# A change to a kernel

A Trainium2 kernel in raw Bass. Each change is traced through the code before it is run; then its result is given, and at the end why.

## The inputs

The reference program's inputs, by name, type and shape:

~~~text
x: float32 [32, 64, 128]
ctx_1024: float32 [32, 1601, 128]
mask_BxS2_bf1: bool [32, 1601]
L0_xattn_self_out_w: float32 [128, 128]
L0_xattn_self_out_b: float32 [128]
L0_xattn_cross_in_w: float32 [384, 128]
L0_xattn_cross_in_b: float32 [384]
L0_xattn_cross_out_w: float32 [128, 128]
L0_xattn_cross_out_b: float32 [128]
L0_xattn_ln1_g: float32 [128]
L0_xattn_ln1_b: float32 [128]
L0_xattn_ln2_g: float32 [128]
L0_xattn_ln2_b: float32 [128]
L0_xattn_ln3_g: float32 [128]
L0_xattn_ln3_b: float32 [128]
L0_xattn_ffn_w1: float32 [512, 128]
L0_xattn_ffn_b1: float32 [512]
L0_xattn_ffn_w2: float32 [128, 512]
L0_xattn_ffn_b2: float32 [128]
L0_attn_Wq: float32 [128, 128]
L0_attn_Wk: float32 [128, 128]
L0_attn_Wv: float32 [128, 128]
L0_attn_Wo: float32 [128, 128]
L0_attn_fmq_w: float32 [16, 16]
L0_attn_fmq_b: float32 [16]
L0_attn_fmk_w: float32 [16, 16]
L0_attn_fmk_b: float32 [16]
L0_attn_rms_w: float32 [16]
L0_ffn_Wr: float32 [128, 8]
L0_ffn_br: float32 [8]
L0_ffn_W1: float32 [8, 128, 192]
L0_ffn_b1: float32 [8, 192]
L0_ffn_W2: float32 [8, 192, 128]
L0_ffn_b2: float32 [8, 128]
L1_xattn_Wq: float32 [1024, 128]
L1_xattn_Wkv: float32 [2048, 128]
L1_xattn_Wout: float32 [128, 1024]
L1_xattn_b_out: float32 [128]
L1_attn_wq: float32 [128, 128]
L1_attn_bq: float32 [128]
L1_attn_wk: float32 [128, 128]
L1_attn_bk: float32 [128]
L1_attn_wv: float32 [128, 128]
L1_attn_bv: float32 [128]
L1_attn_wg: float32 [128, 128]
L1_attn_bg: float32 [128]
L1_attn_wo: float32 [128, 128]
L1_attn_bo: float32 [128]
L1_attn_wd: float32 [16, 128]
L1_attn_bd: float32 [16]
L1_attn_gamma: float32 [128]
L1_attn_beta: float32 [128]
L1_ffn_Wr: float32 [128, 8]
L1_ffn_br: float32 [8]
L1_ffn_W1: float32 [8, 128, 512]
L1_ffn_b1: float32 [8, 512]
L1_ffn_W2: float32 [8, 128, 512]
L1_ffn_b2: float32 [8, 512]
L1_ffn_W3: float32 [8, 512, 128]
L1_ffn_b3: float32 [8, 128]
~~~

## The kernel

This version passes the check below. Parts that the changes do not touch are left out, as marked.

~~~python
from contextlib import ExitStack
import numpy as np
import concourse.bass as bass
from concourse import mybir
P = 128
B, L, D = 32, 64, 128
S = 1601
PAIRS = B // 2
G = 4
GROUPS = PAIRS // G
H = 16
HD = D // H
HP = H // 2
LH = 8
LD = D // LH
XD = 64
# ... lines 17 to 19 left out
E = 8
# ... lines 21 to 23 left out
U1 = E * F1 // P
FT = F2 // P
# ... lines 26 to 32 left out
KL = S - (KT - 1) * P
F32 = mybir.dt.float32
BF16 = mybir.dt.bfloat16
F16 = mybir.dt.float16
U8 = mybir.dt.uint8
# ... lines 38 to 44 stand in the diff
        at[name] = (n, w)
        n += w
    return at, n
W_ITEMS = [("self_out", D), ("c_wq", 4 * P), ("c_wk", P), ("c_wv", D), ("c_out", D), ("ffn1", F0), ("ffn2", F0),
           ("l_wq", D), ("l_wk", D), ("l_wv", D), ("l_wo", D), ("l_fq", D), ("l_fk", D),
           ("r1", E), ("r2", E), ("m1_b1", U1), ("m2_b1", E * FT), ("m2_b2", E * FT),
           ("a_wq", D), ("a_wqT", D), ("a_wk", D), ("a_wkT", D), ("a_wv", D), ("a_wg", D), ("a_wd", H), ("a_wo", D),
           ("c_bq", 4), ("c_bk", 1), ("c_bv", 1), ("ffn_b1", F0 // P), ("l_bq", 1), ("l_bk", 1), ("ln1_gc", 1), ("ln1_bc", 1), ("c_out_bc", 1), ("ln2_gc", 1), ("ln2_bc", 1), ("ffn_b2c", 1), ("a_bq", 1), ("a_bk", 1)]
W_AT, W_N = layout(W_ITEMS)
R_ITEMS = [("self_out_b", D),
           ("ln3_g", D), ("ln3_b", D), ("rms", D), ("x_b", D), ("a_bv", D), ("a_bg", D),
           ("a_bd", H), ("a_bo", D), ("a_g", D), ("a_b", D), ("br1", E), ("br2", E)]
R_AT, R_N = layout(R_ITEMS)
C_ITEMS = [("ident", P), ("head8", H), ("head16", LH), ("stack", L), ("half", 2), ("avg64", P), ("avg512", P),
# ... lines 59 to 112 left out
class Stage:
    pass
def build(nc, A, out, stages=STAGES):
    ctx = ExitStack()
    with ctx:
        c = Shared()
        c.nc, c.A, c.out = nc, A, out
        c.sem = lambda name: ctx.enter_context(nc.semaphore(name))
        sb = lambda name, shape, dt=F32: ctx.enter_context(nc.sbuf_tensor(name, shape, dt))
        c.ps = ctx.enter_context(nc.psum_tensor("banks", [P, 8, 512], F32))
        c.w = sb("weights", [P, W_N])
        c.r = sb("rows", [P, R_N])
# ... lines 125 to 127 left out
        c.xT = sb("xT", [P, PAIRS + 1, D])
        c.o = sb("o", [P, PAIRS, D])
        c.fold = sb("fold", [P, H, D])
        c.foldv = sb("foldv", [P, H, D])
# ... lines 132 to 139 left out
        def W(name, a=0, b=None):
            s, n = W_AT[name]
            return c.w[:, s + a:s + (n if b is None else b)]
        def R(name):
            s, n = R_AT[name]
            return c.r[:, s:s + n]
        def C(name, a=0, b=None):
            s, n = C_AT[name]
            return c.c[:, s + a:s + (n if b is None else b)]
        c.W, c.R, c.C = W, R, C
# ... lines 150 to 156 stand in the diff
            left -= len(segment)
            sems = []
            def new_sem(name):
                sems.append(nc.alloc_semaphore(name=name))
                return sems[-1]
# ... lines 162 to 167 left out
def run_segment(c, parts, last):
    nc = c.nc
    before = []
    for m in parts:
        m.before, before = before, m.after
    with nc.Block() as block:
# ... lines 174 to 182 left out
        def _(sp):
            run("sp", sp)
            if last:
                for s, v in before:
                    sp.wait_ge(s, v)
                sp.dma_start(c.out.rearrange("(i b) l d -> (b l) i d", b=2), c.x[:]).then_inc(c.stored, 16)
                sp.wait_ge(c.stored, 16)
# ... lines 190 to 204 left out
    def f32(self, *shape):
        n = int(np.prod(shape))
        v = self.c.arena[:, self.at:self.at + n]
        self.at += n
        assert self.at <= self.c.ARENA, self.at
        if len(shape) > 1:
            names = "abcdef"[:len(shape)]
            v = v.rearrange(f"p ({' '.join(names)}) -> p {' '.join(names)}", **dict(zip(names[1:], shape[1:])))
        return v
# ... lines 214 to 228 left out
def spread(ap, n, axis=2):
    if axis == 2:
        return ap.unsqueeze(2).to_broadcast([P, ap.shape[1], n])
    return ap.unsqueeze(1).to_broadcast([P, n, ap.shape[1]])
def setup(c):
    A = c.A
    m = Stage()
    constant = c.sem("constants_set")
    def sp(eng):
        eng.dma_start(c.w[:], A["weights"]).then_inc(c.loaded, 16)
        eng.dma_start(c.r[:], A["rows"]).then_inc(c.loaded, 16)
        eng.dma_start(c.c[:], A["consts"]).then_inc(c.loaded, 16)
        eng.dma_start(c.x[:], A["x"].rearrange("(i b) l d -> (b l) i d", b=2)).then_inc(c.loaded, 16)
    def pool(eng):
        eng.memset(c.xT[:, PAIRS, :], 0.0).then_inc(constant, 1)
        eng.memset(c.one[:], 1.0).then_inc(constant, 1)
        eng.memset(c.dec[:], -5.0 * LN2).then_inc(constant, 1)
        eng.memset(c.eps[:], EPS).then_inc(constant, 1)
        eng.memset(c.power[:], -0.5).then_inc(constant, 1)
    m.engines = dict(sp=sp, pool=pool)
    m.after = [(c.loaded, 64), (constant, 5)]
    return m
def settle(c, dve):
    n = c.spared % 64
    dve.memset(c.spare[:, n:n + 1], 0.0)
    c.spared += 1
def wait_if(eng, sem, value):
    if value > 0:
        eng.wait_ge(sem, value)
class Norm:
    def __init__(self, c, k, name, affine=None):
        self.c, self.affine = c, affine
        self.stats = k.f32(G, 6)
        self.mv = k.f32(G, 2)
        self.rstd = k.f32(G, 1)
        self.s_stats, self.s_mv, self.s_rstd = (c.sem(f"{name}_{n}") for n in ("stats", "mean_var", "rstd"))
        self.log = k.f32(G)
        self.s_log = c.sem(f"{name}_log")
        self.ready = c.sem(f"{name}_ready")
        if affine:
            self.s_n, self.s_g = c.sem(f"{name}_normed"), c.sem(f"{name}_scaled")
    def dve(self, eng, g, src, dst, wait=None):
        for j in range(G):
            if wait:
                wait(j)
            eng.bn_stats(self.stats[:, j, :], src(j)).then_inc(self.s_stats, 1)
        for j in range(G):
            eng.wait_ge(self.s_stats, nth(g, j))
            settle(self.c, eng)
            eng.bn_aggr(self.mv[:, j, :], self.stats[:, j, :]).then_inc(self.s_mv, 1)
# ... lines 279 to 284 left out
        if self.affine:
            for j in range(G):
                eng.wait_ge(self.s_n, nth(g, j))
                eng.tensor_tensor(dst(j), dst(j), self.c.R(self.affine[0]), ALU.mult).then_inc(self.s_g, 1)
            for j in range(G):
                eng.wait_ge(self.s_g, nth(g, j))
                eng.tensor_tensor(dst(j), dst(j), self.c.R(self.affine[1]), ALU.add).then_inc(self.ready, 1)
    def act(self, eng, g):
        eng.wait_ge(self.s_mv, g * G + G)
        eng.activation(self.log, self.mv[:, :, 1], ACT.Ln, bias=self.c.eps[:, 0:1]).then_inc(self.s_log, 1)
        eng.wait_ge(self.s_log, g + 1)
        eng.activation(self.rstd[:, :, 0], self.log, ACT.Exp, scale=-0.5).then_inc(self.s_rstd, 1)
class Norms:
    def __init__(self, c, k, name):
        self.c = c
        self.stats, self.mv = k.f32(PAIRS, 6), k.f32(PAIRS, 2)
        self.var, self.rstd = k.f32(PAIRS), k.f32(PAIRS)
        self.s_stats, self.s_mv, self.s_var, self.s_rstd, self.ready = (
# ... lines 303 to 314 stand in the diff
            eng.wait_ge(self.s_mv, g * G + G)
            eng.tensor_tensor(self.var[:, r], self.mv[:, r, 1], self.c.eps[:].to_broadcast([P, G]), ALU.add).then_inc(self.s_var, 1)
            eng.wait_ge(self.s_var, g + 1)
            eng.tensor_tensor(self.rstd[:, r], self.var[:, r], self.c.power[:].to_broadcast([P, G]),
                              ALU.pow).then_inc(self.s_rstd, 1)
    def dve_apply(self, eng, g, src, dst):
        eng.wait_ge(self.s_rstd, g + 1)
        for i in range(g * G, g * G + G):
            eng.tensor_scalar(dst(i), src(i), self.mv[:, i, 0:1], self.rstd[:, i:i + 1], ALU.subtract,
                              ALU.mult).then_inc(self.ready, 1)
class Turn:
    def __init__(self, c, name):
        self.c = c
        self.ps, self.ready = c.sem(f"{name}_psum"), c.sem(f"{name}_ready")
    def pe(self, eng, g, src, bank, made):
        for j in range(G):
            eng.wait_ge(made, nth(g, j))
            eng.transpose(bank(j), src(j), self.c.C("ident")).then_inc(self.ps, 1)
    def act(self, eng, g, bank, dst, **kw):
        for j in range(G):
            eng.wait_ge(self.ps, nth(g, j))
            eng.activation(dst(j), bank(j), ACT.Identity if kw else ACT.Copy, **kw).then_inc(self.ready, 1)
class HeadMix:
    def __init__(self, c, k, name):
        self.c = c
        self.spread = k.f32(G, 2, H * L)
# ... lines 341 to 390 left out
    def act_turn(self, eng, g):
        c = self.c
        for j in range(G):
            eng.wait_ge(self.s_ptps, nth(g, j))
            eng.activation(self.pt[:, j, :].rearrange("p (x n) -> p x n", x=2), c.ps[:, 2 * j:2 * j + 2, :],
                           ACT.Copy).then_inc(self.s_pt, 1)
# ... lines 397 to 409 left out
def self_attention(c):
    m = Stage()
    k = Carver(c)
    N = PAIRS
    scale = D ** -0.5
    xn, on = c.o, c.y
# ... lines 416 to 422 left out
    stats, mv, var, rstd = k.f32(G, 6), k.f32(G, 2), k.f32(G), k.f32(G)
# ... lines 424 to 428 left out
    QUAD = (0, 2, 1, 3)
    LAST = N + 6
    def pe(eng):
        def scores(i, y):
            bank = 2 * (i % 2)
            at = slice(y * 4 * L, (y + 1) * 4 * L)
            if y == 0:
                wait_if(eng, s["marked"], i - 1)
                eng.wait_ge(s["xT"], i // G + 1)
# ... lines 438 to 446 left out
        def turn(i):
            wait_if(eng, s["probs"], i)
            if i == 0:
                eng.wait_ge(s["xT"], GROUPS)
# ... lines 451 to 458 left out
        def mix(i):
# ... lines 460 to 463 left out
            for n in range(HP):
                hp = 2 * QUAD[n // 2] + n % 2
# ... lines 466 to 575 left out
    def pool(eng):
        eng.memset(vals.rearrange("p i b h e d -> p (i b h e d)"), 0.0).then_inc(s["preset"], 1)
        eng.wait_ge(s["preset"], 1)
        for h2 in range(2):
            r = slice(h2 * L, (h2 + 1) * L)
            eng.memset(vals[r, :, :, :, h2, HD:HV].rearrange("p i b h d -> p (i b h) d"), 1.0).then_inc(s["preset"], 1)
        eng.wait_ge(s["preset"], 3)
        norms.pool(eng)
        for g in range(GROUPS):
            eng.wait_ge(s["mean_var"], 4 * g + 4)
            wait_if(eng, s["normed"], 4 * g)
            eng.tensor_tensor(var, mv[:, :, 1], c.eps[:].to_broadcast([P, G]), ALU.add).then_inc(s["var"], 1)
            eng.wait_ge(s["var"], g + 1)
            eng.tensor_tensor(rstd, var, c.power[:].to_broadcast([P, G]), ALU.pow).then_inc(s["rstd"], 1)
    def dve(eng):
# ... lines 591 to 593 left out
        def held(i, h):
# ... lines 595 to 618 left out
        def measure(g):
            eng.wait_ge(s["proj"], g + 1)
            for j in range(G):
                eng.bn_stats(stats[:, j, :], c.ps[:, 7, j * D:(j + 1) * D]).then_inc(s["stats"], 1)
            for j in range(G):
                eng.wait_ge(s["stats"], nth(g, j))
                settle(c, eng)
                eng.bn_aggr(mv[:, j, :], stats[:, j, :]).then_inc(s["mean_var"], 1)
# ... lines 627 to 644 left out
    m.engines = dict(pe=pe, dve=dve, act=act, pool=pool)
    m.after = [(s["yT"], GROUPS)]
    return m
def cross_attention_0(c):
# ... lines 649 to 658 left out
    qf, qt = k.f32(4, L), k.f32(4, L)
# ... lines 660 to 665 left out
    sem = lambda n: c.sem(f"x0_{n}")
# ... lines 667 to 671 left out
    q_ps, q_made, q_high, q_low, q_part, q_spread = (sem(f"q_{n}") for n in ("psum", "made", "high", "low", "part", "spread"))
# ... lines 673 to 677 left out
    o_ps, o_masked, s1_made, f_ps, f_rec, f_out = (sem(f"o_{n}") for n in (
        "psum", "masked", "summed", "final_psum", "recip", "out"))
    chunks = [(0, 512), (512, 1024), (1024, 1536), (1536, S)]
    UNITS = 4
    flat = lambda a: a.rearrange("p s q -> p (s q)")
    def later(i, v, by):
        return i + (v + by) // UNITS, (v + by) % UNITS
    def unit_no(i, v):
        return i * UNITS + v
# ... lines 687 to 689 left out
    def sp(eng):
# ... lines 691 to 721 left out
    def pool(eng):
# ... lines 723 to 731 left out
        def split_queries(i, b):
            n = i * 2 + b + 1
            eng.wait_ge(q_made, n)
            eng.tensor_tensor(flat(qhi), flat(qf), c.one[:].to_broadcast([P, 4 * L]), ALU.mult).then_inc(q_high, 1)
# ... lines 736 to 738 left out
            eng.tensor_tensor(qx, qf, qt, ALU.add).then_inc(q_part, 1)
# ... lines 740 to 754 left out
    def pe(eng):
        held = {}
        def take_bank7(until):
            if held["until"] is not None:
                eng.wait_ge(*held["until"])
            held["until"] = until
        def keys(i, b, n):
            take_bank7((k_copied, i * 8 + 4 * b + n + 1))
# ... lines 763 to 765 left out
            eng.matmul(c.ps[:, 7, 0:z - a], c.W("c_wk"), ctxT[:, b, a:z], start=True, stop=True).then_inc(k_ps, 1)
        def values(i, b, n):
            take_bank7((v_made, i * 8 + 4 * b + n + 1))
            for kt in range(4 * n, min(4 * n + 4, KT)):
                w = P if kt < KT - 1 else KL
                mm = eng.matmul(c.ps[0:w, 7, (kt % 4) * P:(kt % 4 + 1) * P], ctxT[:, b, kt * P:kt * P + w],
                                c.W("c_wv"), start=True, stop=True)
            mm.then_inc(v_ps, 1)
# ... lines 774 to 780 stand in the diff
            take_bank7((q4b_made, unit_no(i, v) + 1))
            eng.wait_ge(l_made, unit_no(i, v) + 1)
            for s2 in range(2):
                o = c.ps[:, 7, s2 * P:(s2 + 1) * P]
# ... lines 785 to 792 stand in the diff
                eng.matmul(c.ps[r, 7, at:at + L], c.C(a), s1, start=True, stop=False)
                mm = eng.matmul(c.ps[r, 7, at:at + L], c.C(b), om[:, 3, :], start=False, stop=True)
            mm.then_inc(f_ps, 1)
        def maxima(i, v, a):
            b, sh = v // 2, v % 2
            n = unit_no(i, v)
# ... lines 799 to 801 left out
            for rt in range(2):
                wait_if(eng, a_max, n * 14 + 2 * a + rt - 1)
                h = slice(rt * L, rt * L + L)
# ... lines 805 to 813 left out
        def scores(i, v, st):
            b, sh = v // 2, v % 2
            at = 7 * v + st
            if st == 0:
                eng.wait_ge(q4b_made, unit_no(i, v) + 1)
# ... lines 819 to 830 left out
        def mix(i, v, st):
# ... lines 832 to 834 left out
            if st == 0:
                wait_if(eng, o_masked, unit_no(i, v))
# ... lines 837 to 858 left out
        for a in range(STEPS):
            maxima(0, 0, a)
        queries(0, 1)
        shifts(0, 0)
        maxima(0, 1, 0)
        maxima(0, 1, 1)
        scores(0, 0, 0)
        scores(0, 0, 1)
        def body(i, more):
# ... lines 868 to 896 stand in the diff
        pairs(eng, body)
        final(PAIRS - 1, UNITS - 1)
    def dve(eng):
# ... lines 900 to 906 stand in the diff
            for rt in range(2):
                eng.wait_ge(a_ps, n * 14 + 2 * a + rt + 1)
                if a < 6:
                    o = mxp[:, v % 2, a // 3, rt, a % 3:a % 3 + 1]
                    s = c.ps[:, rt, :]
                else:
                    o = mxp[:, v % 2, :, rt, 3]
                    s = c.ps[:, rt, 0:2 * KL].rearrange("p (s n) -> p s n", n=KL)
                eng.tensor_reduce(o, s, AX, ALU.max).then_inc(a_max, 1)
        def spread_max(i, v):
            n = unit_no(i, v)
# ... lines 918 to 939 left out
        def final(i, v):
            n = unit_no(i, v)
            b, r = v // 2, slice(v % 2 * L, v % 2 * L + L)
            eng.wait_ge(f_ps, n + 1)
            eng.reciprocal(rd[r, :], c.ps[r, 7, L:2 * L]).then_inc(f_rec, 1)
            eng.wait_ge(f_rec, n + 1)
            eng.tensor_tensor(c.o[r, i, b * L:(b + 1) * L], c.ps[r, 7, 0:L], rd[r, :], ALU.mult).then_inc(f_out, 1)
        eng.tensor_copy(unit, c.C("ident")).then_inc(unit_made, 1)
# ... lines 948 to 955 left out
        queries(0, 1)
        add_shift(0, 0)
        maxima(0, 1, 0)
        maxima(0, 1, 1)
        def body(i, more):
            for v in range(UNITS):
                here = lambda by: more or v + by < UNITS
                old = i + v > 0
                for st in range(STEPS):
                    if st == 0 and old:
                        mask_mix(*later(i, v, -1))
                    if st < 5:
                        if here(1):
# ... lines 969 to 982 stand in the diff
    def act(eng):
        def keys(i, b, n):
            a, z = chunks[n]
            eng.wait_ge(k_ps, i * 8 + 4 * b + n + 1)
            wait_if(eng, k_split, i * 8 + 4 * b + n - 3)
            eng.activation(kf[:, a:z], c.ps[:, 7, 0:z - a], ACT.Identity, bias=c.W("c_bk")).then_inc(k_copied, 1)
        def values(i, b, n):
# ... lines 990 to 995 left out
            eng.activation(o, s, ACT.Copy).then_inc(v_made, 1)
        def exps(i, v, st):
# ... lines 998 to 1000 left out
            w, n = (P, 512) if st < STEPS - 1 else (KL, 256)
# ... lines 1002 to 1007 left out
        for n in range(4):
            keys(0, 1, n)
        def body(i, more):
            for v in range(UNITS):
# ... lines 1012 to 1019 stand in the diff
                        elif more:
                            keys(i + 1, v // 2, n)
        pairs(eng, body)
    m.engines = dict(sp=sp, pool=pool, pe=pe, dve=dve, act=act)
    m.after = [(f_out, PAIRS * UNITS)]
    return m
def rows(buf):
    return lambda j: buf[:, j, :]
def feed_forward(c):
    m = Stage()
    k = Carver(c)
# ... lines 1031 to 1034 left out
    stats, mv, var, rstd = k.f32(2, G, 6), k.f32(2, G, 2), k.f32(2, G), k.f32(2, G)
# ... lines 1036 to 1041 left out
    def pe(eng):
# ... lines 1043 to 1051 left out
        def turn(g):
# ... lines 1053 to 1085 left out
    def act(eng):
        def inputs(g):
            wait_if(eng, s["proj"], g - 1)
            eng.activation(oT[:, g % 2, :], grp(c.o, g), ACT.Identity, bias=c.W("c_bv")).then_inc(s["o_copied"], 1)
            eng.activation(xb[:, g % 2, :], grp(c.xT, g), ACT.Identity, bias=c.W("c_out_bc")).then_inc(s["xb"], 1)
        inputs(0)
        inputs(1)
        for g in range(GROUPS):
# ... lines 1094 to 1099 left out
            eng.activation(x2b[:, g % 2, :], x2T[:, g % 2, :], ACT.Identity, bias=c.W("ffn_b2c")).then_inc(s["x2b"], 1)
# ... lines 1101 to 1107 left out
    def pool(eng):
        def deviation(g, n, mv, var, rstd):
            eng.wait_ge(s["mean_var" + n], 4 * g + 4)
            eng.tensor_tensor(var[:, g % 2, :], mv[:, g % 2, :, 1], c.eps[:].to_broadcast([P, G]), ALU.add)\
               .then_inc(s["var" + n], 1)
            eng.wait_ge(s["var" + n], g + 1)
            eng.tensor_tensor(rstd[:, g % 2, :], var[:, g % 2, :], c.power[:].to_broadcast([P, G]), ALU.pow)\
               .then_inc(s["rstd" + n], 1)
        for g in range(GROUPS + 2):
            if g < GROUPS:
                deviation(g, "2", mv, var, rstd)
            if g >= 2:
                deviation(g - 2, "3", mv3, var3, rstd3)
    def dve(eng):
        def measure(g, bank, n, stats, mv):
            for j in range(G):
                eng.bn_stats(stats[:, g % 2, j, :], c.ps[:, bank, j * D:(j + 1) * D]).then_inc(s["stats" + n], 1)
            for j in range(G):
                eng.wait_ge(s["stats" + n], nth(g, j))
                settle(c, eng)
                eng.bn_aggr(mv[:, g % 2, j, :], stats[:, g % 2, j, :]).then_inc(s["mean_var" + n], 1)
# ... lines 1129 to 1156 left out
    m.engines = dict(pe=pe, dve=dve, act=act, pool=pool)
    m.after = [(s["x_ready"], GROUPS)]
    return m
def linear_attention(c):
    m = Stage()
    k = Carver(c)
    N = PAIRS
    xn, on = c.y, c.o
# ... lines 1165 to 1249 left out
    def act(eng):
        eng.wait_ge(s["fold_psum"], 1)
        eng.activation(wq, c.ps[:, 0, 0:D], ACT.Copy).then_inc(s["folded"], 1)
        eng.activation(wk, c.ps[:, 0, D:2 * D], ACT.Copy).then_inc(s["folded"], 1)
        eng.activation(nbk, c.W("l_bk"), ACT.Copy, scale=-1.0).then_inc(s["folded"], 1)
        for g in range(GROUPS):
            eng.wait_ge(s["turned"], g + 1)
            eng.activation(grp(c.xT, g), c.ps[:, 4 + g, :], ACT.Copy).then_inc(s["xT"], 1)
        eng.wait_ge(s["offsets"], 2)
        eng.wait_ge(s["folded"], 3)
# ... lines 1260 to 1270 left out
        eng.activation(lg, ss, ACT.Ln, scale=1.0 / LD, bias=c.eps[:, 0:1]).then_inc(s["logs"], 1)
        eng.wait_ge(s["logs"], 1)
        eng.activation(rr, lg, ACT.Exp, scale=-0.5).then_inc(s["rstd"], 1)
        for g in range(GROUPS):
            eng.wait_ge(s["oT_psum"], g + 1)
            eng.activation(oT[:, g, :], c.ps[:, g, :], ACT.Copy).then_inc(s["oT"], 1)
    def pool(eng):
        norms.pool(eng)
# ... lines 1279 to 1320 left out
    m.engines = dict(pe=pe, dve=dve, act=act, pool=pool)
    m.after = [(s["x_ready"], GROUPS)]
    return m
def mixture(c, layer):
# ... lines 1325 to 1327 left out
    N = PAIRS
    if layer == 1:
        w1, w2, w3 = k.f32(E * F1), None, k.f32(2 * E * D)
        units, bias, router, row = U1, "m1_b1", "r1", "br1"
        need = lambda e: [(3 * e // 2, 2 * e), (3 * e // 2 + 1, 2 * e + 1)]
    else:
        w1, w2, w3 = k.f32(E * F2), k.f32(E * F2), k.f32(E * FT * D)
        units, bias, router, row = E * FT, "m2_b1", "r2", "br2"
        need = lambda e: [(e * FT + f, e * FT + f) for f in range(FT)]
    bo = k.f32(G * D)
    xn = k.f32(N, D)
    stats, mv, var, rstd = k.f32(N, 6), k.f32(N, 2), k.f32(N), k.f32(N)
    lg, ex, sm, rs = k.f32(N, E), k.f32(N, E), k.f32(N), k.f32(N)
    NS = 6
    pr, rest, m8 = k.f32(N, E + NS), k.f32(N, E + NS), k.f32(N, 8)
    comb, combT = k.f32(N, E), k.f32(P)
    NH = 4
    hT = k.f32(NH, G * P)
    gate = k.f32(2, G * P) if layer == 2 else None
    names = ["w_loaded", "sentinels", "stats", "mean_var", "var", "rstd", "normed", "turned_psum", "xT", "logits", "biased",
# ... lines 1348 to 1353 stand in the diff
    def sp(eng):
# ... lines 1355 to 1360 stand in the diff
            for j in range(G):
                i = g * G + j
                eng.wait_ge(s["normed"], i + 1)
                mm = eng.transpose(c.ps[:, g, j * P:(j + 1) * P], xn[:, i, :], c.C("ident"))
            mm.then_inc(s["turned_psum"], 1)
        for g in range(GROUPS):
            eng.wait_ge(s["xT"], g + 1)
            for j in range(G):
                i = g * G + j
                mm = eng.matmul(c.ps[:, 6, i * E:(i + 1) * E], c.xT[:, i, :], c.W(router), start=True, stop=True)
        mm.then_inc(s["logits"], 1)
        eng.wait_ge(s["w_loaded"], 16 * nw)
        def hidden(g, u):
# ... lines 1374 to 1376 left out
            if layer == 1:
                eng.matmul(c.ps[:, n % 2, :], w1[:, w], xT(g), start=True, stop=True).then_inc(s["hidden_psum"], 1)
            else:
                bk = 2 * (n % 2)
                eng.matmul(c.ps[:, bk, :], w1[:, w], xT(g), start=True, stop=True)
                eng.matmul(c.ps[:, bk + 1, :], w2[:, w], xT(g), start=True, stop=True).then_inc(s["hidden_psum"], 1)
        def results(g, e):
            n = g * E + e
            wait_if(eng, s["out_added"], n - 1)
            eng.wait_ge(s["hidden"], g * units + need(e)[-1][0] + 1)
            for j in range(G):
                for x, (u, wo) in enumerate(need(e)):
                    mm = eng.matmul(c.ps[:, 4 + e % 2, j * P:(j + 1) * P], hT[:, (g * units + u) % NH, j * P:(j + 1) * P],
                                    w3[:, wo * D:(wo + 1) * D], start=x == 0, stop=x == len(need(e)) - 1)
            mm.then_inc(s["out_psum"], 1)
        def biases(g):
            if g == 0:
                eng.wait_ge(s["comb"], 1)
                eng.transpose(c.ps[:, 7, 0:P], comb.rearrange("p i e -> p (i e)"), c.C("ident")).then_inc(s["combT_psum"], 1)
                eng.wait_ge(s["combT"], 1)
            else:
# ... lines 1398 to 1403 stand in the diff
                while ahead < GROUPS * units and ahead <= g * units + need(e)[-1][0] + 1:
                    hidden(ahead // units, ahead % units)
                    ahead += 1
# ... lines 1407 to 1412 stand in the diff
            eng.wait_ge(s["out_psum"], v // units * E + last_use[v % units] + 1)
    def act(eng):
        for g in range(GROUPS):
            eng.wait_ge(s["turned_psum"], g + 1)
            eng.activation(xT(g), c.ps[:, g, :], ACT.Copy).then_inc(s["xT"], 1)
        eng.wait_ge(s["shifted"], 1)
        eng.activation(ex.rearrange("p i e -> p (i e)"), lg.rearrange("p i e -> p (i e)"), ACT.Exp).then_inc(s["exps"], 1)
# ... lines 1420 to 1427 stand in the diff
            if layer == 1:
                free_hidden(eng, n)
                eng.activation(hT[:, n % NH, :], c.ps[:, n % 2, :], ACT.Gelu, bias=c.W(bias, u, u + 1)).then_inc(s["hidden"], 1)
            else:
# ... lines 1432 to 1442 stand in the diff
            eng.bn_stats(stats[:, i, :], c.x[:, i, :]).then_inc(s["stats"], 1)
        for i in range(N):
            eng.wait_ge(s["stats"], i + 1)
            settle(c, eng)
            eng.bn_aggr(mv[:, i, :], stats[:, i, :]).then_inc(s["mean_var"], 1)
        eng.wait_ge(s["rstd"], 1)
        for i in range(N):
            eng.tensor_scalar(xn[:, i, :], c.x[:, i, :], mv[:, i, 0:1], rstd[:, i:i + 1], ALU.subtract,
                              ALU.mult).then_inc(s["normed"], 1)
        eng.wait_ge(s["logits"], 1)
        eng.tensor_tensor(lg, c.ps[:, 6, 0:N * E].rearrange("p (i e) -> p i e", e=E),
                          c.R(row).unsqueeze(1).to_broadcast([P, N, E]), ALU.add).then_inc(s["biased"], 1)
        eng.wait_ge(s["biased"], 1)
        if layer == 2:
            eng.tensor_copy(pr[:, :, 0:E], lg).then_inc(s["probs"], 1)
        eng.tensor_reduce(sm, lg, AX, ALU.max).then_inc(s["max"], 1)
        eng.wait_ge(s["max"], 1)
        eng.tensor_tensor(lg, lg, spread(sm, E), ALU.subtract).then_inc(s["shifted"], 1)
        eng.wait_ge(s["exps"], 1)
        if layer == 1:
# ... lines 1463 to 1466 left out
            eng.tensor_tensor(pr[:, :, 0:E], ex, spread(sm, E), ALU.mult).then_inc(s["probs"], 1)
# ... lines 1468 to 1482 left out
        else:
# ... lines 1484 to 1490 left out
            eng.tensor_tensor(comb, ex, spread(sm, E), ALU.mult).then_inc(s["comb"], 1)
        eng.wait_ge(s["comb"], 1)
        def results(g, e):
            n = g * E + e
            eng.wait_ge(s["out_psum"], n + 1)
            wait_if(eng, s["out_added"], n)
            if e == 2:
                eng.wait_ge(s["bias_added"], g + 1)
# ... lines 1499 to 1502 left out
                                                in1=x, op0=ALU.mult, op1=ALU.add)
            last.then_inc(s["out_added"], 1)
            if e == 1:
                eng.wait_ge(s["bias_psum"], g + 1)
# ... lines 1507 to 1512 stand in the diff
                    for f in range(FT):
                        n = g * units + e * FT + f
                        if f == 2 and n > 2:
                            results((n - FT) // units, e - 1 if e else E - 1)
                        eng.wait_ge(s["gate"], n + 1)
                        free_hidden(eng, n)
                        eng.scalar_tensor_tensor(out=hT[:, n % NH, :], in0=c.ps[:, 2 * (n % 2) + 1, :],
                                                 scalar=c.W("m2_b2", n % units, n % units + 1), in1=gate[:, n % 2, :],
# ... lines 1521 to 1574 stand in the diff
    T = HP
    TILES = B * T
    TOP = 2048.0
    k = Carver(c)
    ctxT = k.f32(S)
    ch, cl = k.bf16(2, S + 1), k.bf16(2, S + 1)
    qf = c.y[:].rearrange("p (b i) d -> p b (i d)", b=2)
# ... lines 1582 to 1596 left out
    sem = lambda n: c.sem(f"x1_{n}")
# ... lines 1598 to 1601 left out
    peaked, floored, inverse, units, diag_made = (sem(n) for n in ("ctx_peak", "peak_floored", "peak_inverse", "ctx_unit",
# ... lines 1603 to 1608 left out
    t_ps, t_high, t_low = sem("turned_psum"), sem("turned_high"), sem("turned_low")
    mixed, u_made = sem("mixed_pair"), sem("mix_copied")
    bias_ready, y_ps, recips, y_added = sem("bias_ready"), sem("y_psum"), sem("recips"), sem("y_added")
    f_ps, out_made = sem("out_psum"), sem("out_made")
# ... lines 1613 to 1618 left out
    def sp(eng):
        n = (KT - 1) * P
        eng.wait_ge(padded, 1)
        for bt in range(B):
            b = bt % 2
            if bt > 0:
                eng.wait_ge(ctx_split, bt)
                eng.wait_ge(peaked, bt)
            eng.dma_start(ctxT, c.A["ctxT"][bt]).then_inc(ctxT_loaded, 16)
            wait_if(eng, hidden, bt - 1)
            eng.dma_start(mrow8[:, b, 0:S], c.A["mask"][bt:bt + 1, :].to_broadcast([P, S])).then_inc(mask_loaded[b], 16)
            wait_if(eng, n_split, bt)
            eng.dma_start(ctxn[:, 0:KT - 1, :], c.A["ctx"][bt, 0:n, :].rearrange("(t p) d -> p t d", p=P)).then_inc(ctx_loaded, 16)
            eng.dma_start(ctxn[0:KL, KT - 1, :], c.A["ctx"][bt, n:S, :]).then_inc(ctx_loaded, 16)
    def pool(eng):
# ... lines 1634 to 1636 left out
        for bt in range(B):
# ... lines 1638 to 1647 left out
            eng.tensor_tensor(qh[:, b, :], qf[:, b, :], one(H * L), ALU.mult).then_inc(q_high, 1)
            eng.wait_ge(q_high, bt + 1)
            eng.tensor_tensor(ql[:, b, :], qf[:, b, :], qh[:, b, :], ALU.subtract).then_inc(q_split, 1)
            eng.wait_ge(ctx_loaded, bt * 32 + 32)
            eng.wait_ge(row_made, bt + 1)
            eng.tensor_tensor(ctxn, ctxn, spread(row, KT, axis=1), ALU.mult).then_inc(n_scaled, 1)
# ... lines 1654 to 1658 left out
    def pe(eng):
        small = {"until": None}
        def take_bank6(until):
            if small["until"] is not None:
                eng.wait_ge(*small["until"])
            small["until"] = until
        def scores(g, half):
            b, hp = g // T % 2, g % T
# ... lines 1667 to 1678 left out
        def turn(g, gr):
# ... lines 1680 to 1702 left out
        def queries(i, x):
            take_bank6((q_made, i * 4 + x + 1))
            for h in range(4):
                mm = eng.matmul(c.ps[:, 6, h * P:(h + 1) * P], c.fold[:, 4 * x + h, :], c.xT[:, i, :], start=True, stop=True)
            mm.then_inc(q_ps, 1)
# ... lines 1708 to 1720 left out
        def final(bt):
            b = bt % 2
            take_bank6((out_made, bt + 1))
            mm = eng.matmul(c.ps[b * L:(b + 1) * L, 6, 0:D], c.C("stack"), acc[:, b, :], start=True, stop=True)
            mm.then_inc(f_ps, 1)
# ... lines 1726 to 1732 left out
        for g in range(TILES + LATE):
            bt, hp = g // T, g % T
# ... lines 1735 to 1764 left out
    def dve(eng):
# ... lines 1766 to 1770 left out
        def maxima(g, half):
            a, z = halves[half]
            eng.wait_ge(scored[half], g + 1)
            if half == 0:
                wait_if(eng, t_ps, 4 * (g - 3))
                if g % T == 0:
                    eng.wait_ge(hidden, g // T + 1)
            src = c.ps[:, 2 * half:2 * half + 2, :].rearrange("p x n -> p (x n)")[:, 0:z - a]
            settle(c, eng)
            eng.tensor_tensor_reduce(out=sm[:, g % 4, a:z], in0=src, in1=hide[:, g // T % 2, a:z], scale=1.0,
                                     scalar=-BIG, op0=ALU.add, op1=ALU.max,
                                     accum_out=mx[:, g % 4, half:half + 1]).then_inc(taken[half], 1)
            if half == 1:
                eng.wait_ge(taken[0], g + 1)
                eng.wait_ge(taken[1], g + 1)
                eng.tensor_scalar(nmx[:, g % 4, :], mx[:, g % 4, 0:1], mx[:, g % 4, 1:2], -scale, ALU.max,
                                  ALU.mult).then_inc(shift, 1)
# ... lines 1788 to 1799 left out
            eng.tensor_scalar(diag, c.C("ident"), per_peak, TOP, ALU.mult, ALU.mult).then_inc(diag_made, 1)
        def project(t):
            bt, hp = t // T, t % T
# ... lines 1803 to 1817 left out
        def final(bt):
            b = bt % 2
            x = c.x[b * L:(b + 1) * L, bt // 2, :]
            eng.wait_ge(f_ps, bt + 1)
            eng.tensor_tensor(x, c.ps[b * L:(b + 1) * L, 6, 0:D], x, ALU.add).then_inc(out_made, 1)
# ... lines 1823 to 1827 left out
        for g in range(TILES + LATE):
            bt, hp = g // T, g % T
# ... lines 1830 to 1847 left out
    def act(eng):
# ... lines 1849 to 1852 left out
        def exp(g):
            b, hp = g // T % 2, g % T
# ... lines 1855 to 1864 left out
        def queries(i, x):
            eng.wait_ge(q_ps, i * 4 + x + 1)
            wait_if(eng, q_split, i * 2)
            o = qf.rearrange("p b (h q) -> p h b q", q=L)[:, 4 * x:4 * x + 4]
            eng.activation(o, c.ps[:, 6, :].rearrange("p (h b q) -> p h b q", b=2, q=L), ACT.Copy).then_inc(q_made, 1)
# ... lines 1870 to 1878 left out
        for g in range(TILES + LATE):
            bt, hp = g // T, g % T
# ... lines 1881 to 1894 left out
    m.engines = dict(sp=sp, pool=pool, pe=pe, dve=dve, act=act)
    m.after = [(out_made, B)]
    return m
def rotary_attention(c):
    m = Stage()
    k = Carver(c)
    N = PAIRS
    xn, qT, gate, on = c.fold, c.foldv, c.y, c.o
# ... lines 1903 to 1924 left out
    QUAD = (0, 2, 1, 3)
# ... lines 1926 to 1928 left out
    def pe(eng):
# ... lines 1930 to 2001 left out
        def turn(i):
# ... lines 2003 to 2010 left out
        def mix(i):
# ... lines 2012 to 2015 left out
            for n in range(HP):
                hp = 2 * QUAD[n // 2] + n % 2
# ... lines 2018 to 2103 left out
        eng.activation(flat, flat, ACT.Identity, bias=c.one[:, 0:1]).then_inc(s["decay_e1"], 1)
# ... lines 2105 to 2107 left out
        eng.activation(flat, flat, ACT.Exp, scale=-8.0 * LN2, bias=c.dec[:, 0:1]).then_inc(s["decay_x"], 1)
        eng.wait_ge(s["decay_x"], 1)
        eng.activation(flat, flat, ACT.Ln, scale=-1.0, bias=c.one[:, 0:1]).then_inc(s["decay"], 1)
# ... lines 2111 to 2137 left out
    def pool(eng):
        eng.memset(vals.rearrange("p i b h e d -> p (i b h e d)"), 0.0).then_inc(s["preset"], 1)
        eng.wait_ge(s["preset"], 1)
        for h2 in range(2):
            r = slice(h2 * L, (h2 + 1) * L)
            eng.memset(vals[r, :, :, :, h2, HD:HV].rearrange("p i b h d -> p (i b h) d"), 1.0).then_inc(s["preset"], 1)
        eng.wait_ge(s["preset"], 3)
        norms.pool(eng)
        def distances(i):
            eng.wait_ge(s["decay"], 1)
            wait_if(eng, s["scores"], i - 1)
            for x in range(2):
                eng.tensor_tensor(heads(dd[:, i % 2, x * 512:(x + 1) * 512], LH), spread(c.C("dist"), LH, 1),
                                  spread(dk[:, i, x * LH:(x + 1) * LH], L), ALU.mult).then_inc(s["dist"], 1)
        for i in range(N):
            distances(i)
# ... lines 2154 to 2237 left out
    m.engines = dict(pe=pe, dve=dve, act=act, pool=pool)
    m.after = [(s["x_ready"], GROUPS)]
    return m
def mixture_1(c):
    return mixture(c, 2)
_INS = ["x", "ctxT", "ctx", "mask", "weights", "rows", "consts", "m1w1", "m1w2", "m1bo", "m2w1", "m2w2", "m2w3", "m2bo", "xw"]
def kernel(**inputs):
# ... lines 2245 to 2284 left out
    w = dict(self_out=v["L0_xattn_self_out_w"].T, c_wq=wq, c_wk=ciw[D + kq].T, c_wv=ciw[2 * D:].T,
# ... lines 2286 to 2293 left out
             c_bq=bq, c_bk=col(cib[D + kq]), c_bv=col(cib[2 * D:]), ffn_b1=rows_of(v["L0_xattn_ffn_b1"].reshape(-1, 1)),
# ... lines 2295 to 2304 left out
    a = dict(
# ... lines 2306 to 2308 left out
        rows=_np.broadcast_to(_np.concatenate([row(v[r[n]], width) for n, width in R_ITEMS])[None], (P, R_N)),
# ... lines 2310 to 2314 left out
        xw=_np.concatenate([rows_of(t) for t in (v["L1_xattn_Wq"], v["L1_xattn_Wkv"][:H * XD], v["L1_xattn_Wkv"][H * XD:],
# ... lines 2316 to 2327 left out
~~~

## The check

Each version is built for the chip and then run in the instruction-level simulator with its race detector on. The run must end, and the outputs must be finite and agree with the reference within bounds. A version can fail by a data race, a semaphore race, a deadlock, NaN or inf, wrong values, a read of memory that it has not written, or a refusal by the build. The simulator fills memory that was never written with NaN and refuses most reads of bytes that still belong to an earlier tile.

## Change 1, to the kernel above

~~~diff
--- before.py
+++ after.py
@@ -38,7 +38,7 @@
 ALU = mybir.AluOpType
 ACT = mybir.ActivationFunctionType
 AX = mybir.AxisListType.X
-STAGES = 9
+STAGES = 8
 def layout(items):
     at, n = {}, 0
     for name, w in items:
@@ -150,7 +150,7 @@
         c.loaded = ctx.enter_context(nc.semaphore("inputs_loaded"))
         c.stored = ctx.enter_context(nc.semaphore("output_stored"))
         segments = [[setup, self_attention, cross_attention_0, feed_forward, linear_attention],
-                    [mixture_0, queries_1], [cross_attention_1], [rotary_attention, mixture_1]]
+                    [mixture_0], [cross_attention_1], [rotary_attention, mixture_1]]
         left = stages + 1
         for n, segment in enumerate(segments):
             segment = segment[:left]
@@ -303,12 +303,14 @@
             c.sem(f"{name}_{n}") for n in ("stats", "mean_var", "var", "rstd", "normed"))
     def dve_stats(self, eng, src):
         for g in range(GROUPS):
-            for i in range(g * G, g * G + G):
-                eng.bn_stats(self.stats[:, i, :], src(i)).then_inc(self.s_stats, 1)
-            for i in range(g * G, g * G + G):
-                eng.wait_ge(self.s_stats, i + 1)
-                settle(self.c, eng)
-                eng.bn_aggr(self.mv[:, i, :], self.stats[:, i, :]).then_inc(self.s_mv, 1)
+            self.dve_measure(eng, g, src)
+    def dve_measure(self, eng, g, src):
+        for i in range(g * G, g * G + G):
+            eng.bn_stats(self.stats[:, i, :], src(i)).then_inc(self.s_stats, 1)
+        for i in range(g * G, g * G + G):
+            eng.wait_ge(self.s_stats, i + 1)
+            settle(self.c, eng)
+            eng.bn_aggr(self.mv[:, i, :], self.stats[:, i, :]).then_inc(self.s_mv, 1)
     def pool(self, eng):
         for g in range(GROUPS):
             r = slice(g * G, g * G + G)
@@ -774,7 +776,7 @@
         def queries(i, b):
             take_bank7((q_made, i * 2 + b + 1))
             for s in range(4):
-                mm = eng.matmul(c.ps[:, 7, s * L:(s + 1) * L], c.W("c_wq", s * P, (s + 1) * P),
+                mm = eng.matmul(c.ps[:, 7, 2 * P + s * L:2 * P + (s + 1) * L], c.W("c_wq", s * P, (s + 1) * P),
                                 c.xT[:, i, b * L:(b + 1) * L], start=True, stop=True)
             mm.then_inc(q_ps, 1)
         def shifts(i, v):
@@ -785,8 +787,11 @@
                 eng.matmul(o, lt[:, s2, :], unit, start=True, stop=False)
                 mm = eng.matmul(o, unit, q4a[:, v // 2, 2 * (v % 2) + s2, :], start=False, stop=True)
             mm.then_inc(m_ps, 1)
-        def final(i, v):
-            take_bank7((f_out, unit_no(i, v) + 1))
+        def final(i, v, alone=True):
+            if alone:
+                take_bank7((f_out, unit_no(i, v) + 1))
+            else:
+                held["until"] = (f_out, unit_no(i, v) + 1)
             eng.wait_ge(s1_made, unit_no(i, v) + 1)
             r = slice(v % 2 * L, v % 2 * L + L)
             for at, a, b in ((0, "num_a", "num_b"), (L, "den_a", "den_b")):
@@ -868,29 +873,32 @@
             for v in range(UNITS):
                 b = v // 2
                 here = lambda by: more or v + by < UNITS
+                asks = v % 2 == 1 and more
                 for st in range(STEPS):
                     if st < 5:
                         if here(1):
                             maxima(*later(i, v, 1), st + 2)
-                    elif here(2):
-                        maxima(*later(i, v, 2), st - 5)
-                    if st < 4:
-                        n = st
+                    elif st == 5 and here(2):
+                        maxima(*later(i, v, 2), 0)
+                    if st == 2:
+                        if asks:
+                            queries(i + 1, v // 2)
+                        if i + v > 0:
+                            final(*later(i, v, -1), alone=not asks)
+                    elif st < 5:
+                        n = st - (st > 2)
                         if v % 2 == 0:
                             if here(2):
                                 values(*((i, 1) if v == 0 else (i + 1, 0)), n)
                         elif more:
                             keys(i + 1, v // 2, n)
-                    elif st == 4:
-                        if i + v > 0:
-                            final(*later(i, v, -1))
-                    elif st == 6 and v % 2 == 1 and more:
-                        queries(i + 1, v // 2)
                     mix(i, v, st)
                     if st < 5:
                         scores(i, v, st + 2)
                     if st == 5 and here(1):
                         shifts(*later(i, v, 1))
+                    if st == 6 and here(2):
+                        maxima(*later(i, v, 2), 1)
                 if here(1):
                     scores(*later(i, v, 1), 0)
                     scores(*later(i, v, 1), 1)
@@ -900,7 +908,7 @@
         def queries(i, b):
             eng.wait_ge(q_ps, i * 2 + b + 1)
             wait_if(eng, q_spread, i * 4 + 2 * b)
-            eng.tensor_tensor(qf, c.ps[:, 7, 0:4 * L].rearrange("p (s q) -> p s q", q=L), spread(c.W("c_bq"), L),
+            eng.tensor_tensor(qf, c.ps[:, 7, 2 * P:2 * P + 4 * L].rearrange("p (s q) -> p s q", q=L), spread(c.W("c_bq"), L),
                               ALU.add).then_inc(q_made, 1)
         def maxima(i, v, a):
             n = unit_no(i, v)
@@ -969,14 +977,15 @@
                             maxima(*later(i, v, 1), st + 2)
                     elif here(2):
                         maxima(*later(i, v, 2), st - 5)
+                    if st == 2 and v % 2 == 1 and more:
+                        eng.wait_ge(f_ps, unit_no(i, v))
+                        queries(i + 1, v // 2)
+                    if st == 2 and old:
+                        final(*later(i, v, -1))
                     if st == 4 and here(1):
                         spread_max(*later(i, v, 1))
-                    if st == 4 and old:
-                        final(*later(i, v, -1))
                     if st == 5 and here(1):
                         add_shift(*later(i, v, 1))
-                    if st == 6 and v % 2 == 1 and more:
-                        queries(i + 1, v // 2)
         pairs(eng, body)
         mask_mix(PAIRS - 1, UNITS - 1)
         final(PAIRS - 1, UNITS - 1)
@@ -1012,8 +1021,8 @@
                 here = lambda by: more or v + by < UNITS
                 for st in range(STEPS):
                     exps(i, v, st)
-                    if 1 <= st < 5:
-                        n = st - 1
+                    if st in (1, 2, 4, 5):
+                        n = st - 1 - (st > 3)
                         if v % 2 == 0:
                             if here(2):
                                 values(*((i, 1) if v == 0 else (i + 1, 0)), n)
@@ -1348,6 +1357,10 @@
              "max", "shifted", "exps", "sums", "recips", "probs", "top8", "marked", "chosen", "comb", "combT_psum", "combT",
              "bias_psum", "bias_added", "hidden_psum", "gate", "hidden", "out_psum", "out_added"]
     s = {n: c.sem(f"{nm}_{n}") for n in names}
+    if layer == 1:
+        xw = k.f32(4, HP * D)
+        q_norms = Norms(c, k, "q1")
+        q = {n: c.sem(f"q1_{n}") for n in ("w_loaded", "fold_psum", "folded", "turned_psum", "xT")}
     A = c.A
     last_use = {u: e for e in range(E) for u, _ in need(e)}
     xT = lambda g: c.xT[:, g * G:(g + 1) * G, :].rearrange("p i d -> p (i d)")
@@ -1355,6 +1368,8 @@
         for w, name in (((w1, "m1w1"), (w3, "m1w2"), (bo, "m1bo")) if layer == 1 else
                         ((w1, "m2w1"), (w2, "m2w2"), (w3, "m2w3"), (bo, "m2bo"))):
             eng.dma_start(w, A[name]).then_inc(s["w_loaded"], 16)
+        if layer == 1:
+            eng.dma_start(xw.rearrange("p a n -> p (a n)"), A["xw"]).then_inc(q["w_loaded"], 16)
     nw = 3 if layer == 1 else 4
     def pe(eng):
         for g in range(GROUPS):
@@ -1398,6 +1413,26 @@
                 eng.wait_ge(s["bias_added"], g)
             r = slice(g * G * E, (g + 1) * G * E)
             eng.matmul(c.ps[:, 6, :], combT[r, :], bo[r, :], start=True, stop=True).then_inc(s["bias_psum"], 1)
+        def fold(f):
+            a, t = f // 4, f % 4
+            if f == 0:
+                eng.wait_ge(q["w_loaded"], 16)
+            wait_if(eng, q["folded"], f)
+            for x in range(2):
+                hp = 2 * t + x
+                for h2 in range(2):
+                    r = slice(h2 * XD, (h2 + 1) * XD)
+                    mm = eng.matmul(c.ps[:, 2 + h2, x * D:(x + 1) * D], xw[r, 2 * a, hp * D:(hp + 1) * D],
+                                    xw[r, 2 * a + 1, hp * D:(hp + 1) * D], start=True, stop=True)
+            mm.then_inc(q["fold_psum"], 1)
+        def turn_queries(g):
+            eng.wait_ge(q["folded"], 8)
+            wait_if(eng, q["xT"], g - 1)
+            for j in range(G):
+                i = g * G + j
+                eng.wait_ge(q_norms.ready, i + 1)
+                mm = eng.transpose(c.ps[:, 2 + g % 2, j * P:(j + 1) * P], xn[:, i, :], c.C("ident"))
+            mm.then_inc(q["turned_psum"], 1)
         ahead = 0
         for g in range(GROUPS):
             for e in range(E):
@@ -1407,6 +1442,12 @@
                 results(g, e)
                 if e == 1:
                     biases(g)
+                if layer == 1 and g == 0:
+                    fold(e)
+                if layer == 1 and g > 0 and e == 6:
+                    turn_queries(g - 1)
+        if layer == 1:
+            turn_queries(GROUPS - 1)
     def free_hidden(eng, n):
         v = n - NH
         if v >= 0:
@@ -1420,8 +1461,22 @@
         def weights():
             eng.wait_ge(s["combT_psum"], 1)
             eng.activation(combT, c.ps[:, 7, 0:P], ACT.Copy).then_inc(s["combT"], 1)
+        def fold(f):
+            dst = (c.fold, c.foldv)[f // 4]
+            t = f % 4
+            eng.wait_ge(q["fold_psum"], f + 1)
+            eng.activation(dst[:, 4 * t:4 * t + 4, :].rearrange("p (x h) d -> p h x d", h=2),
+                           c.ps[:, 2:4, 0:2 * D].rearrange("p h (x d) -> p h x d", x=2), ACT.Copy).then_inc(q["folded"], 1)
+        def turn_queries(g):
+            eng.wait_ge(q["turned_psum"], g + 1)
+            eng.activation(xT(g), c.ps[:, 2 + g % 2, :], ACT.Copy).then_inc(q["xT"], 1)
+        folds = {(need(e)[-1][0] + 3): e for e in range(E)}
         for n in range(GROUPS * units):
             u = n % units
+            if layer == 1 and n in folds:
+                fold(folds[n])
+            if layer == 1 and n >= units and n % units == units - 1 and n // units > 0:
+                turn_queries(n // units - 1)
             if n == need(1)[-1][0] + 2:
                 weights()
             eng.wait_ge(s["hidden_psum"], n + 1)
@@ -1432,11 +1487,15 @@
                 wait_if(eng, s["hidden"], n - 1)
                 eng.activation(gate[:, n % 2, :], c.ps[:, 2 * (n % 2), :], ACT.Silu,
                                bias=c.W(bias, u, u + 1)).then_inc(s["gate"], 1)
+        if layer == 1:
+            turn_queries(GROUPS - 1)
     def pool(eng):
         eng.wait_ge(s["mean_var"], N)
         eng.tensor_tensor(var, mv[:, :, 1], c.eps[:].to_broadcast([P, N]), ALU.add).then_inc(s["var"], 1)
         eng.wait_ge(s["var"], 1)
         eng.tensor_tensor(rstd, var, c.power[:].to_broadcast([P, N]), ALU.pow).then_inc(s["rstd"], 1)
+        if layer == 1:
+            q_norms.pool(eng)
     def dve(eng):
         eng.memset(pr[:, :, E:E + NS], BIG).then_inc(s["sentinels"], 1)
         for i in range(N):
@@ -1507,6 +1566,9 @@
                 eng.wait_ge(s["out_added"], n + 1)
                 x = c.x[:, g * G:(g + 1) * G, :].rearrange("p i d -> p (i d)")
                 eng.tensor_tensor(x, c.ps[:, 6, :], x, ALU.add).then_inc(s["bias_added"], 1)
+        def measure(g):
+            eng.wait_ge(s["out_added"], g * E + E)
+            q_norms.dve_measure(eng, g, lambda i: c.x[:, i, :])
         for g in range(GROUPS):
             for e in range(E):
                 if layer == 2:
@@ -1521,54 +1583,21 @@
                                                  op0=ALU.add, op1=ALU.mult).then_inc(s["hidden"], 1)
                 else:
                     results(g, e)
+                    if g > 0 and e == 2:
+                        measure(g - 1)
+                    if g > 0 and e == 5:
+                        eng.wait_ge(s["turned_psum"], GROUPS)
+                        q_norms.dve_apply(eng, g - 1, lambda i: c.x[:, i, :], lambda i: xn[:, i, :])
+        if layer == 1:
+            measure(GROUPS - 1)
+            q_norms.dve_apply(eng, GROUPS - 1, lambda i: c.x[:, i, :], lambda i: xn[:, i, :])
         if layer == 2:
             results(GROUPS - 1, E - 1)
     m.engines = dict(sp=sp, pe=pe, dve=dve, act=act, pool=pool)
-    m.after = [(s["out_added"], GROUPS * E), (s["bias_added"], GROUPS)]
+    m.after = [(s["out_added"], GROUPS * E), (s["bias_added"], GROUPS)] + ([(q["xT"], GROUPS)] if layer == 1 else [])
     return m
 def mixture_0(c):
     return mixture(c, 1)
-def queries_1(c):
-    m = Stage()
-    k = Carver(c)
-    w = k.f32(4, HP * D)
-    xn = k.f32(G, D)
-    pre, turn = Norm(c, k, "q1_pre"), Turn(c, "q1_xT")
-    s = {n: c.sem(f"q1_{n}") for n in ("w_loaded", "fold_psum", "folded")}
-    def sp(eng):
-        eng.dma_start(w.rearrange("p a n -> p (a n)"), c.A["xw"]).then_inc(s["w_loaded"], 16)
-    def pe(eng):
-        eng.wait_ge(s["w_loaded"], 16)
-        for a in range(2):
-            if a == 1:
-                eng.wait_ge(s["folded"], 4)
-            for q in range(4):
-                for h2 in range(2):
-                    r = slice(h2 * XD, (h2 + 1) * XD)
-                    for x in range(2):
-                        hp = 2 * q + x
-                        mm = eng.matmul(c.ps[:, 2 * q + h2, x * D:(x + 1) * D], w[r, 2 * a, hp * D:(hp + 1) * D],
-                                        w[r, 2 * a + 1, hp * D:(hp + 1) * D], start=True, stop=True)
-                mm.then_inc(s["fold_psum"], 1)
-        eng.wait_ge(s["folded"], 8)
-        for g in range(GROUPS):
-            turn.pe(eng, g, rows(xn), lambda j: c.ps[:, 2 * j, 0:P], pre.ready)
-    def act(eng):
-        for a, dst in ((0, c.fold), (1, c.foldv)):
-            for q in range(4):
-                eng.wait_ge(s["fold_psum"], 4 * a + q + 1)
-                eng.activation(dst[:, 4 * q:4 * q + 4, :].rearrange("p (x h) d -> p h x d", h=2),
-                               c.ps[:, 2 * q:2 * q + 2, 0:2 * D].rearrange("p h (x d) -> p h x d", x=2),
-                               ACT.Copy).then_inc(s["folded"], 1)
-        for g in range(GROUPS):
-            pre.act(eng, g)
-            turn.act(eng, g, lambda j: c.ps[:, 2 * j, 0:P], lambda j: c.xT[:, g * G + j, :])
-    def dve(eng):
-        for g in range(GROUPS):
-            pre.dve(eng, g, lambda j: c.x[:, g * G + j, :], rows(xn), wait=lambda j: wait_if(eng, turn.ready, g * G))
-    m.engines = dict(sp=sp, pe=pe, dve=dve, act=act)
-    m.after = [(turn.ready, PAIRS), (s["folded"], 8)]
-    return m
 def cross_attention_1(c):
     m = Stage()
     scale = XD ** -0.5
~~~

### Trace

1. Hunks in order.
 - STAGES 9 to 8; `queries_1` leaves the segment list.
 - `Norms.dve_stats` is split to expose `dve_measure`.
 - cross_attention_0 PE: `queries` moves to bank 7 columns 256..511; `final` gains `alone`; the body reorders bank 7 users and `maxima`.
 - cross_attention_0 DVE: new query offset; `final` and `queries` at st 2.
 - cross_attention_0 ACT: keys/values at st 1, 2, 4, 5.
 - mixture: `xw` (4096 floats), `q_norms` and five semaphores for layer 1; sp, pe, act, pool and dve gain fold, turn and norm work on banks 2 and 3; `m.after` gains `q["xT"]`.
 - `queries_1` is removed.

2. Stage count. `left = stages + 1` is 9, and the segments hold 5 + 1 + 1 + 2 = 9 stages, so none is cut off.

3. `dve_measure` is the old loop body. For g=0 it waits for 1..4 and for g=3 for 13..16; `dve_stats` still calls it for every g.

4. Bank 7 shared by `queries` and `final`. Does PE write the bank while DVE reads it? At (0,1), st 2, PE takes the bank, writes columns 256..511 and increments q_ps. `final(0,0,alone=False)` then writes columns 0..127 without waiting for q_made. DVE at the same point does `eng.wait_ge(f_ps, unit_no(i, v))`, which is f_ps >= 1, and `final(0,0)` gives exactly that. For (3,1) it is 13 and `final(3,0)` is unit 12, giving 13. The query read therefore starts after both writers.

5. Do start flags in `final` harm the queries? The Trainium skill's PSUM page says first_mm clears bits, not data, and the query groups are closed. The values stay. `final`'s two groups close one after the other.

6. Who protects the bank afterwards? `held["until"]` becomes f_out. DVE issues the query read before `final`, whose last instruction increments f_out, and the DVE queue is strict FIFO. The next tenant waits for f_out, so both reads are behind it. With `asks` true, v is odd, so i+v > 0 always holds and `final` always follows.

7. Tenant order. PE: n0 at st 0, n1 at st 1, queries/final at st 2, n2 at st 3, n3 at st 4, shifts at st 5. From `n = st - (st > 2)`: 0, 1, 2, 3. ACT from `st - 1 - (st > 3)` at 1, 2, 4, 5: 0, 1, 2, 3. Can it jam? PE n3 at st 4 waits for ACT n2 after exps(4); PE has issued scores step 5 and mix(3). Shifts at st 5 wait for ACT n3 after exps(5), and mix(5) is already issued. PE n2 at st 3 waits for DVE `final` at st 2, behind maxima step 4, which PE issued first. No cycle among the printed lines.

8. Maxima order: PE step 0 of unit+2 at st 5, step 1 at st 6 after mix. DVE reads step 0 at st 5 and step 1 at st 6 in the same sequence, so the a_ps and a_max counts match. For v=2 the target is (i+1,0), whose queries are issued at (i,1).

9. Moving queries from st 6 to st 2 weakens any order that was only implied by q_ps. Who still reads q4a slot 0 at (i,1), st 2? `shifts(i,1)` was at (i,0) st 5 and maxima(i,1) ended at (i,0) st 4, both before. Scores wait for q4b_made, but their operands, pool's write waits and the place of s1_made are left out. This is a residue, not a finding.

10. Mixture space. `need` for layer 1 ends at unit 11, so U1 is 12, F1 is 192, and w1 + w3 + xw = 1536 + 2048 + 4096 = 7680 floats, plus 160. Layer 2 has a branch `f == 2`, so FT >= 3 and its three weights take at least 9216, plus gate. Layer 1 stays smaller.

11. Fold on PE. Banks 2 and 3 last held the xn transposes; PE waited for xT 4 before logits. Row halves: h2=0 writes bank 2 and h2=1 writes bank 3, so two row tiles never meet in a bank. `wait_if(folded, f)` protects reuse. The ACT destination 4t + 2x + h matches the old layout, with hp = 2t + x.

12. Fold schedule. `need(e)[-1][0]` is 1,2,4,5,7,8,10,11, so ACT folds at n = 4,5,7,8,10,11,13,14. PE fold(1) needs ACT to finish n=3; at e=1 PE has issued hidden through 3. Fold(4) needs n=7 finished; issued through 8. Fold(7) needs n=12 finished; `ahead` runs through 12 across the group. free_hidden(12) wants the last use of unit 8, e=5, which is done. At n=4 ACT does fold(0), then weights(); PE fold(0) precedes biases(0), so this does not lock.

13. Turn schedule. PE at g=1, e=6 waits for ready 4; DVE applies group 0 after results(1,5), whose out_psum came earlier on PE. ACT turns at n=23, 35, 47. PE results(1,6) needs hidden count 23, that is n=22 finished, which ACT has done before blocking at n=23. The last turn, g=3, follows both loops and waits for xT >= 2, given at n=35.

14. Does ACT overwrite c.xT under a reader? At n=23 it writes group 0, and all hidden(0, .) products are already consumed through hidden_psum. At n=47 it writes group 2. Group 3 is written after n=47 itself. Clean.

15. xn is rewritten by DVE. Its first readers are the PE transposes; DVE has `eng.wait_ge(s["turned_psum"], GROUPS)` before the first apply. PE turns wait for `q_norms.ready`, i+1.

16. c.x and statistics. measure(0) waits for out_added 8, and bias_added was required at e=2, so the sum is complete. Pool waits for s_mv 4, 8, 12, 16 after its first rstd; apply waits for s_rstd g+1. measure(3) waits for 32. The pool norms use eps and the same pow form as elsewhere.

17. Removed waits. The old after-list had folded 8; now xT 4 implies it, since PE turns wait for folded 8 and ACT is FIFO. Names `q1_stats`.. and `q1_w_loaded`.. do not coincide. Transposes at banks 2 and 3 alternate with `xT, g - 1`.

18. Weighing: no printed line yields a fault. The riskiest new access is `final` writing bank 7 beside unread queries, closed by DVE's `eng.wait_ge(f_ps, unit_no(i, v))`. What remains is the hidden pool order and q4a protection in cross_attention_0; a race there would be the likeliest failure. The forecast is a pass.

Verdict before the run: it passes the check (chance of passing: 80 in 100).

### Result

The version passed the check. It also gave the right result on a Trainium2 chip.

## Why change 1 passed

A near version failed with a data race:

~~~text
PsumBankConflict: PSUM bank conflict (core 0): DVE READ(banks) and the earlier PE WRITE(banks) both use PSUM bank 7, partitions 0-31, and nothing orders them: the earlier instruction is PE instruction #974 and engine DVE is only synchronized with PE instructions through #970.
Prior Instruction I-2291 :  PE Matmult out=[dt.float32@banks_set+3648:[[4096, 64], [1, 64]]] in=[dt.float32@arena_set+22677:[[33000, 128], [1, 64]], dt.float32@consts_set+942:[[1908, 128], [1, 64]]] start_tensor_calc=False stop_tensor_calc=True tile_size=(128, 64) tile_position=(0, 0)  update:S[x0_o_final_psum]++1
[cut]
~~~

From that version to this one:

~~~diff
--- before.py
+++ after.py
@@ -979,4 +979,5 @@
                         maxima(*later(i, v, 2), st - 5)
                     if st == 2 and v % 2 == 1 and more:
+                        eng.wait_ge(f_ps, unit_no(i, v))
                         queries(i + 1, v // 2)
                     if st == 2 and old:
~~~

The easiest place to break was bank 7 in `cross_attention_0`. At `st == 2` with `asks` true, PE runs `queries(i + 1, v // 2)`, which increments `q_ps`. It then runs `final(..., alone=False)`, which sets `held["until"]` without waiting for the query reader. So `q_ps` does not cover the later writes to columns 0 to 127. DVE reads columns 256 to 511 on all 128 partitions. `final` writes the same bank on partitions 0 to 63 here, so the two share quadrants.

`eng.wait_ge(f_ps, unit_no(i, v))` stands before DVE's `queries`. At (0,1) it asks for 1, which `final(0,0)` gives; at (3,1) it asks for 13, which unit 12 gives. Afterwards the next tenant waits for `f_out`, which DVE raises after its query read on an in-order queue.

The near version differs by that line alone. Its message names PE #974, a Matmult that updates `x0_o_final_psum` and writes at `banks_set+3648`, which is bank 7 column 64. DVE was synchronized only through #970. The message does not print the DVE reader, but the missing line stands directly before `queries`, whose `tensor_tensor` reads bank 7 after waiting, of PE's semaphores, only for `q_ps`, while DVE's `final` waits for `f_ps` itself.

The deciding rule, that disjoint columns of one bank and quadrant still conflict across engines, comes from the Trainium skill's PSUM page; the message agrees in that it names the conflict by bank and partitions, not by columns.

The trace in hindsight. The forecast was right. Step 4 decided it: it asked whether PE writes the bank while DVE reads it, and closed that with the very line the near version lacks. Step 6 closed the other side through `held["until"]` and `f_out`. The numbers in the steps were recounted, among them 1 and 13 for `f_ps`, folds at 4, 5, 7, 8, 10, 11, 13, 14, turns at 23, 35, 47, and 7680 plus 160 floats. Step 9 rested on left-out lines: pool's waits and the operands of `scores`. Step 7 claimed no cycle only among printed lines. The passing run, with its race detector, settles both for the simulator; the separate correct chip run agrees but proves no ordering.

To carry over. When two producers on PE come to share one PSUM bank under a single hold, check that the reader of the first waits for the last write of the second, even if their columns are disjoint, and that the next tenant waits for the last reader.
